# A change to a kernel

A Trainium2 kernel in raw Bass. Each change is traced through the code before it is run; then its result is given, and at the end why.

## The inputs

From the reference program:

~~~python
kernel_name = 'mk_prb_d1_jaxref_r4_186c12'
_drawn_inputs = setup_inputs
def setup_inputs(seed: int=0):
    np.random.seed(seed)
    _w = jnp.asarray
    def _L0_attn_setup():
        import jax, jax.numpy as jnp
        import numpy as np
        B, N, DIM, H = (2, 512, 256, 16)
        DH = DIM // H
        SCALE = DH ** (-0.5)
        def _rotary_emb(n, d, dtype):
            inv_freq = 1.0 / 10000.0 ** (jnp.arange(0, d, 2, dtype=jnp.float32) / d)
            freqs = jnp.outer(jnp.arange(n, dtype=jnp.float32), inv_freq)
            return jnp.concatenate([freqs, freqs], axis=-1).astype(dtype)
        def _rotate_half(x):
            x1, x2 = jnp.split(x, 2, axis=-1)
            return jnp.concatenate([-x2, x1], axis=-1)
        def _apply_rotary(freqs, t):
            return t * jnp.cos(freqs) + _rotate_half(t) * jnp.sin(freqs)
        key = jax.random.key(seed)
        ks = jax.random.split(key, 4)
        x = jax.random.normal(ks[0], (B, N, DIM), dtype=jnp.float32)
        Wq = jax.random.normal(ks[1], (DIM, DIM), dtype=jnp.float32) * DIM ** (-0.5)
        Wkv = jax.random.normal(ks[2], (DIM, DIM), dtype=jnp.float32) * DIM ** (-0.5)
        Wout = jax.random.normal(ks[3], (DIM, DIM), dtype=jnp.float32) * DIM ** (-0.5)
        bout = jnp.zeros((DIM,), dtype=jnp.float32)
        return {'x': x, 'Wq': Wq, 'Wkv': Wkv, 'Wout': Wout, 'bout': bout}
    _L0_attn_in = _L0_attn_setup()
    def _L0_ffn_setup():
        import jax, jax.numpy as jnp
        import numpy as np
        DIM = 256
        HIDDEN = 768
        SCALE = 1.0 / 127.0
        def _dequant(w_int, dtype):
            return w_int.astype(dtype) * jnp.asarray(SCALE, dtype)
        key = jax.random.key(seed)
        k_x, k_g, k_u, k_d = jax.random.split(key, 4)
        x = jax.random.normal(k_x, (4, 512, DIM), dtype=jnp.float32)
        w_gate = jax.random.randint(k_g, (HIDDEN, DIM), -127, 128, dtype=jnp.int32)
        w_up = jax.random.randint(k_u, (HIDDEN, DIM), -127, 128, dtype=jnp.int32)
        w_down = jax.random.randint(k_d, (DIM, HIDDEN), -127, 128, dtype=jnp.int32)
        return {'x': x, 'w_gate': w_gate, 'w_up': w_up, 'w_down': w_down}
    _L0_ffn_in = _L0_ffn_setup()
    _d = {'L0_attn_x': _L0_attn_in['x'], 'L0_attn_Wq': _L0_attn_in['Wq'], 'L0_attn_Wkv': _L0_attn_in['Wkv'], 'L0_attn_Wout': _L0_attn_in['Wout'], 'L0_attn_bout': _L0_attn_in['bout'], 'L0_ffn_w_gate': _L0_ffn_in['w_gate'], 'L0_ffn_w_up': _L0_ffn_in['w_up'], 'L0_ffn_w_down': _L0_ffn_in['w_down']}
    _x0 = _d['L0_attn_x']
    _d['L0_attn_x'] = jax.random.normal(jax.random.fold_in(jax.random.key(seed), 1), (4, 1024, 256), dtype=_x0.dtype)
    del _x0
    return _d
def setup_inputs(seed=0):
    import zlib
    import numpy as np
    out = dict(_drawn_inputs(seed))
    spreads = {'L0_attn_bout': (0.0, 0.8)}
    factors = {'L0_attn_Wq': 8.0, 'L0_attn_Wkv': 8.0, 'L0_attn_Wout': 8.0}
    for name, (base, spread) in spreads.items():
        noise = np.random.default_rng([zlib.crc32(name.encode()), seed]).standard_normal(out[name].shape)
        drawn = base * np.exp(spread * noise) if base else spread * noise
        out[name] = jnp.asarray(drawn.astype(out[name].dtype))
    for name, factor in factors.items():
        out[name] = (out[name] * factor).astype(out[name].dtype)
    return out
~~~

## The kernel

This version passes the check below. Parts that the changes do not touch are left out, as marked.

~~~python
from contextlib import ExitStack
import numpy as np
import concourse.bass as bass
from concourse import mybir
ALU = mybir.AluOpType
ACT = mybir.ActivationFunctionType
AX = mybir.AxisListType
F32 = mybir.dt.float32
BF16 = mybir.dt.bfloat16
FP16 = mybir.dt.float16
I32 = mybir.dt.int32
P = 128
BATCH, SEQ, DIM = 4, 1024, 256
HEADS, DH = 16, 16
HIDDEN = 768
EPS = 1e-5
DEQUANT = 1.0 / 127.0
H_SCALE = 0.25
CHUNK = 512
CT = CHUNK // P
CPB = SEQ // CHUNK
BT = SEQ // P
NCHUNK = BATCH * CPB
KD = DIM // P
KH = HIDDEN // P
HG = HEADS * DH // P
# ... lines 27 to 30 left out
STEPS = BT
NPART = 2
PROD = 3 * DH
MPARTS = 3
ROWS = PROD + MPARTS
# ... lines 36 to 38 left out
LEAD = 12
T_AT = 6
# ... lines 41 to 55 left out
WHOLE = None
TILE_VALUES = {5: (0, WHOLE), 6: (1, 0), 7: (1, 1), 8: (2, 0), 9: (2, 1), 10: (3, 0), 11: (3, 1), 12: (4, WHOLE),
               13: (5, 0), 14: (5, 1), 15: (6, 0), 16: (6, 1), 17: (7, 0), 18: (7, 1)}
# ... lines 59 to 64 stand in the diff
    parts_d = nc.dram_tensor("parts_d", [2, BATCH * HEADS, NPART * DH, SEQ], FP16).ap()
    o_d = nc.dram_tensor("o_d", [BATCH, HG, P, SEQ], F32).ap()
# ... lines 67 to 69 left out
    with ExitStack() as ctx:
        def sb(name, shape, dt):
            return ctx.enter_context(nc.sbuf_tensor(name, shape, dt))
        def sem(name):
            return ctx.enter_context(nc.semaphore(name))
        identf = sb("identf", [P, P], F32)
        identh = sb("identh", [P, P], FP16)
# ... lines 77 to 80 left out
        scale = sb("scale", [P, 2], F32)
        unit_rows = sb("unit_rows", [MPARTS, SEQ], FP16)
        rope_sb = sb("rope_sb", [P, BT, 2, 2, DH], F32)
        wqkv = sb("wqkv", [P, KD, 2 * DIM], F32)
        wo = sb("wo", [P, HG, DIM], F32)
        bias = sb("bias", [P, DIM], F32)
        wg = sb("wg", [P, KD, HIDDEN], FP16)
        wu = sb("wu", [P, KD, HIDDEN], FP16)
        wd = sb("wd", [P, KH, DIM], FP16)
        x_all = sb("x_all", [P, BATCH * BT, DIM], F32)
        v_all = sb("v_all", [P, BATCH * BT, DIM], F32)
        stats = sb("stats", [P, BATCH * BT, 6], F32)
# ... lines 93 to 98 stand in the diff
        def carve(words, dt, pattern=None, **dims):
            a = arena[:, used[0]:used[0] + words]
            used[0] += words
            if dt != F32:
                a = a.bitcast(dt)
            return a.rearrange(pattern, **dims) if pattern else a
        int_g = carve(KD * HIDDEN, I32, "p (k n) -> p k n", k=KD)
        int_u = carve(KD * HIDDEN, I32, "p (k n) -> p k n", k=KD)
# ... lines 107 to 114 stand in the diff
        used[0] = 0
        after_ints = 2 * KD * HIDDEN + KH * DIM
        parts = [carve(NPART * CHUNK // 2, FP16, "p (s n) -> p s n", s=NPART) for _ in range(4)]
        assert used[0] <= after_ints
        gact = [sb(f"gact{i}", [P, CHUNK], F32) for i in range(2)]
        hid = [sb(f"hid{i}", [P, CHUNK], F32) for i in range(3)]
        hh = sb("hh", [P, KH, CHUNK], FP16)
        hl = sb("hl", [P, KH, CHUNK], FP16)
# ... lines 123 to 143 left out
        olast = [carve(HG * CHUNK, F32, "p (g n) -> p g n", g=HG) for _ in range(2)]
        ilast = [carve(HG * CHUNK, F32, "p (g n) -> p g n", g=HG) for _ in range(2)]
# ... lines 146 to 160 stand in the diff
        xl_ready = sem("xl_ready")
        biased = sem("biased")
        proj_done = sem("proj_done")
        rope_read = sem("rope_read")
        rope_done = sem("rope_done")
        v_kept = sem("v_kept")
        wmax_done = sem("wmax_done")
        wsum_done = sem("wsum_done")
# ... lines 169 to 172 left out
        gate_done = sem("gate_done")
        up_done = sem("up_done")
        silu_done = sem("silu_done")
        hid_done = sem("hid_done")
        hh_done = sem("hh_done")
        hl_done = sem("hl_done")
        turned = sem("turned")
        hi_done = sem("hi_done")
        lo_done = sem("lo_done")
        parts_stored = [sem(f"parts_stored{g}") for g in range(4)]
        down_done = sem("down_done")
        y_done = sem("y_done")
# ... lines 185 to 213 left out
        last_divided = sem("last_divided")
# ... lines 215 to 232 stand in the diff
            return n + (n >= TURN_INDEX)
# ... lines 234 to 240 left out
        def _(sp):
            def store_chunk(b, s):
                c = b * CPB + s
                for g in range(4):
                    sp.wait_ge(lo_done, 4 * c + g + 1)
                    for k in range(NPART):
                        dst = parts_d[g // HG, bass.ds((b * HG + g % HG) * HPG, HPG), k * DH:(k + 1) * DH,
                                      s * CHUNK:(s + 1) * CHUNK]
                        sp.dma_start(dst, parts[g][:, k, :]).then_inc(parts_stored[g], 16)
# ... lines 250 to 278 left out
            def load_tile(b, t, k):
# ... lines 280 to 282 left out
                for g in range(HG):
                    src = inv_groups[bass.ds(b, 1), g, :, tok].rearrange("o h n -> (o h) n")
                    sp.dma_start(itile[k][:, g, :], src.unsqueeze(1).to_broadcast((HPG, DH, P))
                                 ).then_inc(tile_in[k], 16)
            def store_res(b, t, n, k):
                if isinstance(n, int) and n >= LOOP_TILES:
                    sp.wait_ge(late_done, n - LOOP_TILES + 1)
                else:
# ... lines 291 to 309 stand in the diff
            for i in range(RING):
# ... lines 311 to 325 stand in the diff
            def slot(p, j, load, rows, tiles):
# ... lines 327 to 373 left out
            for k in range(4):
                two = slice(2 * k, 2 * k + 2)
                sp.wait_ge(last_res, 2 * k + 2)
                sp.dma_start(out_t[BATCH - 1][:, two, :], rlast[:, two, :]).then_inc(last_stored, 16)
            sp.wait_ge(last_stored, 16 * 4)
            for k in range(2):
                sp.wait_ge(res_free[k], 16 * (1 + (BATCH - 1) * BT // 2))
        @block.tensor
# ... lines 382 to 457 stand in the diff
                    pe.wait_ge(exp_done, before)
                pe.transpose(ps[:, turn_bank, 0:P // 2].bitcast(FP16), mparts[slot_of % 2][:, :], identh[:, :]
                             ).then_inc(mturned, 1)
# ... lines 461 to 493 left out
            def maxima(turn, m, h):
                pl, kt = m // STEPS, m % STEPS
                p, ring, k = turn * RING + pl, pl % RING, 2 * kt + h
                n = MAXES * p + k
                if k == 0:
                    pe.wait_ge(stacks_in[ring], 16 * 8 * (turn + pl // RING + 1))
                if not isinstance(n, int) or n >= 2:
                    pe.wait_ge(max_done, n - 1)
                for a in range(2):
                    top = HEAD_ROWS * a
                    mm = pe.matmul(ps[:, 2 * h + a, :], qs[ring][top:top + PROD, kt * P:(kt + 1) * P],
                                   ks[ring][top:top + PROD, h * CHUNK:(h + 1) * CHUNK], start=True, stop=True)
                mm.then_inc(max_scores, 1)
# ... lines 507 to 511 left out
            def step(turn, ls, last_turn=False, tile=None):
# ... lines 513 to 516 left out
                for half in range(2):
# ... lines 518 to 529 left out
                    if block:
                        values(of, pair, *block, tile)
                    if slot == 2 * T_AT and (not last_turn or pl + 1 < RING):
# ... lines 533 to 546 stand in the diff
                for ls in range(FIRST, FIRST + RING * STEPS):
# ... lines 548 to 563 left out
            for t in range(BT):
                pe.wait_ge(last_divided, t // CT + 1)
                for g in range(HG):
                    mm = pe.matmul(ps[:, t, 0:DIM], olast[t // CT][:, g, t % CT * P:(t % CT + 1) * P], wo[:, g, :],
                                   start=(g == 0), stop=(g == HG - 1))
# ... lines 569 to 615 stand in the diff
                s = turn * RING * STEPS + ls
# ... lines 617 to 662 left out
        def _(dve):
            dve.memset(epsb[:, :], EPS).then_inc(var_done, 1)
            def moments(first, n):
                for t in range(first, first + n):
                    if t % CT == 0:
                        dve.wait_ge(x_in[t // CT], 16)
                    dve.bn_stats(stats[:, t, :], x_all[:, t, :]).then_inc(stats_done, 1)
                    if t > first:
                        dve.wait_ge(stats_done, t)
                        dve.bn_aggr(mv[:, t - 1, :], stats[:, t - 1, :]).then_inc(var_done, 1)
                dve.wait_ge(stats_done, t + 1)
                dve.bn_aggr(mv[:, t, :], stats[:, t, :]).then_inc(var_done, 1)
            def inverse(k, a, b):
# ... lines 676 to 705 stand in the diff
                dve.tensor_tensor(b[:, :, :, 0:half], src[:, :, :, half:DH], sin[:, :, :, 0:half], ALU.mult)
                dve.tensor_tensor(b[:, :, :, half:DH], src[:, :, :, 0:half], sin[:, :, :, half:DH], ALU.mult
                                  ).then_inc(rope_read, 1)
            def rotated(c, t):
                if t == 0:
                    dve.wait_ge(turned, 4 * c)
                    dve.wait_ge(v_kept, c)
                dve.wait_ge(rope_read, CT * c + t + 1)
                dve.tensor_tensor(qk[:, t, :], rope_a[t % 2], rope_b[t % 2], ALU.add).then_inc(rope_done, 1)
# ... lines 715 to 755 stand in the diff
                                      apply_absolute_value=True).then_inc(wmax_done, 1)
                dve.wait_ge(wsum_done, 1)
                dve.tensor_scalar(wsum[:, :], ps[:, 7, 0:2], 1e-30, None, ALU.max).then_inc(wsum_done, 1)
                dve.wait_ge(wsum_done, 2)
                dve.reciprocal(ratio[:, 0:1], wsum[:, 0:1]).then_inc(wsum_done, 1)
                dve.wait_ge(wsum_done, 3)
                dve.tensor_tensor(ratio[:, 1:2], ratio[:, 0:1], wsum[:, 1:2], ALU.mult).then_inc(ratio_done, 1)
            def scale_rope():
# ... lines 764 to 786 stand in the diff
                p = turn * RING + pl
                n = MAXES * p + k
                dve.wait_ge(max_scores, n + 1)
                dve.tensor_reduce(negmax[pl % 2][:, h, :, kt], ps[:, 2 * h:2 * h + 2, :],
                                  AX.X, ALU.max, negate=True).then_inc(max_done, 1)
                if k == 0 and not (isinstance(p, int) and p == 0):
                    combine(p - 1, pl - 1)
# ... lines 794 to 806 left out
            def step(turn, ls, last_turn=False):
                m = ls + LEAD
                q = ls // STEPS
                if not last_turn or m < RING * STEPS:
                    maxima(turn, m, 0)
                    maxima(turn, m, 1)
                if last_turn and m == RING * STEPS:
# ... lines 814 to 822 stand in the diff
                for ls in range(FIRST, FIRST + RING * STEPS):
# ... lines 824 to 839 left out
        def _(pool):
# ... lines 841 to 845 left out
            for k, unit in enumerate((1.0 / M_UNIT[0], M_UNIT[0], 1.0 / M_UNIT[1], M_UNIT[1])):
                pool.memset(munit[:, k, :, :], unit)
            for i in range(2):
# ... lines 849 to 864 stand in the diff
                    ins = pool.tensor_copy(vstage[slot % 2][:, a, :, 0:DH], src)
                ins.then_inc(v_staged, 1)
            def split_max(p, slot):
# ... lines 868 to 877 left out
                pool.tensor_tensor(mrest[:, :, :], rm, mwhole[:, :, :], ALU.subtract).then_inc(msplit, 1)
                pool.wait_ge(msplit, n + 3)
                pool.tensor_tensor(mp[:, :, 1, :], mrest[:, :, :], munit[:, 2, :, :], ALU.mult).then_inc(msplit, 1)
                pool.wait_ge(msplit, n + 4)
# ... lines 882 to 887 stand in the diff
            for i in range(2):
                for a in range(2):
# ... lines 890 to 896 stand in the diff
                pool.wait_ge(wout_done, CREDIT + n - 1)
                pool.tensor_tensor(atile[k], otile[k], itile[k], ALU.mult).then_inc(divided, 1)
# ... lines 899 to 933 left out
    cos, sin = np.cos(angle), np.sin(angle) * sign
    scale = np.array([DH ** -0.5, 1.0], np.float32)
    both = np.stack([cos, sin], 1)[:, :, None, :] * scale[None, None, :, None]
    both = both.reshape(BT, P, 2, 2, DH).transpose(1, 0, 2, 3, 4)
# ... lines 938 to 964 left out
~~~

## The check

Each version is built for the chip and then run in the instruction-level simulator with its race detector on. The run must end, and the outputs must be finite and agree with the reference within bounds. A version can fail by a data race, a semaphore race, a deadlock, NaN or inf, wrong values, a read of memory that it has not written, or a refusal by the build. The simulator fills memory that was never written with NaN and refuses most reads of bytes that still belong to an earlier tile.

## Change 1, to the kernel above

~~~diff
--- before.py
+++ after.py
@@ -59,6 +59,10 @@
 PLAIN_VALUES = {4: (0, 0), 5: (0, 1), 6: (1, 0), 7: (1, 1), 8: (2, 0), 9: (2, 1), 10: (3, 0), 11: (3, 1),
                 12: (4, 0), 13: (4, 1), 14: (5, WHOLE), 15: (6, 0), 16: (6, 1), 17: (7, 0), 18: (7, 1)}
 LOOP_TILES = PAIRS - LAG
+PLAIN = NCHUNK - 2
+GATE_BANKS = (6, 0, 2, 6, 0, 2)
+GATE_BANKS_6 = (0, 2, 0, 2, 4, 6)
+GATE_BANKS_7 = (4, 4, 6, 4, 6, 4)
 def build(nc, x, w_q, w_kv, w_out, b_out, w_gate, w_up, w_down, rope, ident, out):
     xt = x.rearrange("b (t p) d -> b p t d", p=P)
     out_t = out.rearrange("b (t p) d -> b p t d", p=P)
@@ -93,6 +97,7 @@
         mv = sb("mv", [P, BATCH * BT, 2], F32)
         std = sb("std", [P, BATCH * BT], F32)
         rstd = sb("rstd", [P, BATCH * BT], F32)
+        shift = sb("shift", [P, BATCH * BT], F32)
         epsb = sb("epsb", [P, 1], F32)
         arena = sb("arena", [P, 15 * 1024], F32)
         used = [0]
@@ -107,8 +112,8 @@
         int_d = carve(KH * DIM, I32, "p (k n) -> p k n", k=KH)
         xn = carve(CT * DIM, F32, "p (t d) -> p t d", t=CT)
         xnT = carve(KD * CHUNK, F32, "p (k n) -> p k n", k=KD)
-        xh = carve(KD * CHUNK // 2, FP16, "p (k n) -> p k n", k=KD)
-        xl = carve(KD * CHUNK // 2, FP16, "p (k n) -> p k n", k=KD)
+        xh = [carve(KD * CHUNK // 2, FP16, "p (k n) -> p k n", k=KD) for _ in range(2)]
+        xl = [carve(KD * CHUNK // 2, FP16, "p (k n) -> p k n", k=KD) for _ in range(2)]
         rope_a = [carve(2 * DIM, F32) for _ in range(2)]
         rope_b = [carve(2 * DIM, F32) for _ in range(2)]
         qk = carve(CT * 2 * DIM, F32, "p (t n) -> p t n", t=CT)
@@ -146,15 +151,20 @@
         rlast = carve(BT * DIM, F32, "p (t d) -> p t d", t=BT)
         assert used[0] <= 15 * 1024
         ps = ctx.enter_context(nc.psum_tensor("ps", [P, 8, CHUNK], F32))
-        consts_in = sem("consts_in")
+        ident_in = sem("ident_in")
+        rope_in = sem("rope_in")
+        bias_in = sem("bias_in")
         wqkv_in = sem("wqkv_in")
-        ints_in = sem("ints_in")
+        ints_in = [sem(f"ints_in{i}") for i in range(3)]
         x_in = [sem(f"x_in{c}") for c in range(NCHUNK)]
-        weights_ready = sem("weights_ready")
+        identh_ready = sem("identh_ready")
+        wg_ready = sem("wg_ready")
+        wud_ready = sem("wud_ready")
         stats_done = sem("stats_done")
         var_done = sem("var_done")
         std_done = sem("std_done")
         rstd_done = sem("rstd_done")
+        shift_done = sem("shift_done")
         xn_ready = sem("xn_ready")
         xT_ready = sem("xT_ready")
         xT_copied = sem("xT_copied")
@@ -215,18 +225,22 @@
         last_res = sem("last_res")
         last_stored = sem("last_stored")
         block = ctx.enter_context(nc.Block())
-        def bank_proj(t):
-            return ps[:, t, :]
-        def bank_gate(j):
-            return ps[:, (4 + 2 * j) % 8, :]
-        def bank_up(j):
-            return ps[:, (5 + 2 * j) % 8, :]
-        def bank_x(k):
-            return ps[:, k, :]
-        def bank_turn(g):
-            return ps[:, 2 + g, :]
-        def bank_down(t):
-            return ps[:, 6 + t // 2, (t % 2) * DIM:(t % 2 + 1) * DIM]
+        def bank_proj(c, t):
+            return ps[:, t if c < NCHUNK - 1 else 4 + t, :]
+        def first_gate_bank(c, j):
+            return (GATE_BANKS if c < PLAIN else GATE_BANKS_6 if c == PLAIN else GATE_BANKS_7)[j]
+        def bank_gate(c, j):
+            return ps[:, first_gate_bank(c, j), :]
+        def bank_up(c, j):
+            return ps[:, first_gate_bank(c, j) + 1, :]
+        def bank_x(c, k):
+            return ps[:, (4 if c < NCHUNK - 1 else 6) + k, :]
+        def bank_turn(c, g):
+            return ps[:, g if c == PLAIN else 4 + g, :]
+        def bank_down(c, t):
+            if c < PLAIN:
+                return ps[:, 4 + t // 2, (t % 2) * DIM:(t % 2 + 1) * DIM]
+            return ps[:, (6 if c == PLAIN else 4) + t % 2, 0:DIM]
         def ring_index(ls, j):
             kt = ls % STEPS
             n = PER_STEP * kt + j
@@ -291,19 +305,22 @@
                     sp.wait_ge(res_done, n + 1)
                 sp.dma_start(out_t[bass.ds(b, 1), :, bass.ds(t, 1), :].rearrange("o p t d -> p (o t d)"),
                              res[k]).then_inc(res_free[k], 16)
-            for c in range(NCHUNK):
+            def load_x(c):
                 sp.dma_start(x_all[:, c * CT:(c + 1) * CT, :],
                              xt[c // CPB][:, c % CPB * CT:(c % CPB + 1) * CT, :]).then_inc(x_in[c], 16)
-                if c == 1:
-                    sp.dma_start(identf[:, :], ident).then_inc(consts_in, 16)
-                    sp.dma_start(bias[:, :], b_out.rearrange("(o n) -> o n", o=1).to_broadcast((P, DIM))
-                                 ).then_inc(consts_in, 16)
-                    sp.dma_start(wqkv[:, :, 0:DIM], w_q.rearrange("(k p) n -> p k n", p=P)).then_inc(wqkv_in, 16)
-                    sp.dma_start(wqkv[:, :, DIM:], w_kv.rearrange("(k p) n -> p k n", p=P)).then_inc(wqkv_in, 16)
-                    sp.dma_start(rope_sb[:, :, :, :, :], rope).then_inc(consts_in, 16)
-                    sp.dma_start(int_g, w_gate.rearrange("(k p) n -> p k n", p=P)).then_inc(ints_in, 16)
-                    sp.dma_start(int_u, w_up.rearrange("(k p) n -> p k n", p=P)).then_inc(ints_in, 16)
-                    sp.dma_start(int_d, w_down.rearrange("(k p) n -> p k n", p=P)).then_inc(ints_in, 16)
+            load_x(0)
+            sp.dma_start(identf[:, :], ident).then_inc(ident_in, 16)
+            sp.dma_start(wqkv[:, :, 0:DIM], w_q.rearrange("(k p) n -> p k n", p=P)).then_inc(wqkv_in, 16)
+            sp.dma_start(wqkv[:, :, DIM:], w_kv.rearrange("(k p) n -> p k n", p=P)).then_inc(wqkv_in, 16)
+            load_x(1)
+            sp.dma_start(rope_sb[:, :, :, :, :], rope).then_inc(rope_in, 16)
+            sp.dma_start(int_g, w_gate.rearrange("(k p) n -> p k n", p=P)).then_inc(ints_in[0], 16)
+            sp.dma_start(int_u, w_up.rearrange("(k p) n -> p k n", p=P)).then_inc(ints_in[1], 16)
+            sp.dma_start(bias[:, :], b_out.rearrange("(o n) -> o n", o=1).to_broadcast((P, DIM))).then_inc(bias_in, 16)
+            load_x(2)
+            sp.dma_start(int_d, w_down.rearrange("(k p) n -> p k n", p=P)).then_inc(ints_in[2], 16)
+            for c in range(3, NCHUNK):
+                load_x(c)
             for g in range(HG):
                 sp.dma_start(wo[:, g, :], w_out[g * P:(g + 1) * P, :]).then_inc(res_free[g], 16)
             sp.wait_ge(units_set, MPARTS)
@@ -311,15 +328,14 @@
                 for a in range(2):
                     top = HEAD_ROWS * a + PROD
                     sp.dma_start(ks[i][top:top + MPARTS, :], unit_rows[:, :]).then_inc(units_in, 16)
-            store_chunk(0, 0)
-            with sp.Fori(0, BATCH - 1) as i:
-                store_chunk(i, 1)
-                store_chunk(i + 1, 0)
+            for c in range(CPB):
+                store_chunk(0, c)
             for g in range(4):
                 sp.wait_ge(parts_stored[g], 16 * NPART * CPB)
             for p in range(2):
                 load_pair(p, p)
-            store_chunk(BATCH - 1, 1)
+            for c in range(CPB, NCHUNK):
+                store_chunk(c // CPB, c % CPB)
             for g in range(4):
                 sp.wait_ge(parts_stored[g], 16 * NPART * NCHUNK)
             load_mrows(0, 0)
@@ -382,76 +398,117 @@
         def _(pe):
             def turn_x(c):
                 pe.wait_ge(xn_ready, c + 1)
+                if c >= 2 and c < NCHUNK - 1:
+                    pe.wait_ge(y_done, CT * (c - 1))
+                if c == NCHUNK - 1:
+                    pe.wait_ge(lo_done, 4 * (c - 1))
                 for k in range(KD):
                     for t in range(CT):
-                        mm = pe.transpose(bank_x(k)[:, t * P:(t + 1) * P], xn[:, t, k * P:(k + 1) * P], identf[:, :])
-                        if isinstance(c, int) and c + k + t == 0:
+                        mm = pe.transpose(bank_x(c, k)[:, t * P:(t + 1) * P], xn[:, t, k * P:(k + 1) * P], identf[:, :])
+                        if c + k + t == 0:
                             mm.then_inc(wout_done, CREDIT)
                     mm.then_inc(xT_ready, 1)
             def project(c):
                 pe.wait_ge(xT_copied, 2 * KD * (c + 1))
-                pe.wait_ge(lo_done, 4 * c)
+                if c == NCHUNK - 1:
+                    pe.wait_ge(y_done, CT * (c - 1))
                 for t in range(CT):
+                    if c >= 1 and c < NCHUNK - 1 and t % 2 == 0:
+                        pe.wait_ge(silu_done, KH * (c - 1) + 5 + t // 2)
+                        pe.wait_ge(hid_done, KH * (c - 1) + 5 + t // 2)
                     for k in range(KD):
-                        mm = pe.matmul(bank_proj(t), xnT[:, k, t * P:(t + 1) * P], wqkv[:, k, :],
+                        mm = pe.matmul(bank_proj(c, t), xnT[:, k, t * P:(t + 1) * P], wqkv[:, k, :],
                                        start=(k == 0), stop=(k == KD - 1))
                     mm.then_inc(proj_done, 1)
-            def gate_up(c):
-                pe.wait_ge(xl_ready, KD * (c + 1))
-                for j in range(KH):
-                    for which, w, bank, done in ((0, wg, bank_gate(j), gate_done), (1, wu, bank_up(j), up_done)):
-                        if j == 1 and which == 0:
-                            pe.wait_ge(y_done, CT * c)
-                        if j == 2:
-                            pe.wait_ge(rope_read, CT * c + 1 + which)
-                        if j == 3:
-                            pe.wait_ge(rope_read, CT * c + 3 + which)
-                        if j >= 4:
-                            pe.wait_ge((silu_done, hid_done)[which], KH * c + j - 3)
-                        n = 0
-                        for k in range(KD):
-                            for xp in (xh, xl):
-                                mm = pe.matmul(bank, w[:, k, j * P:(j + 1) * P], xp[:, k, :],
-                                               start=(n == 0), stop=(n == 2 * KD - 1))
-                                n += 1
-                        mm.then_inc(done, 1)
+            def gate_up(c, j):
+                if j == 0:
+                    pe.wait_ge(xl_ready, KD * (c + 1))
+                if c == 0 and j == 0:
+                    pe.wait_ge(wg_ready, 1)
+                    pe.wait_ge(wud_ready, 1)
+                if c < PLAIN:
+                    if j == 0 and c:
+                        pe.wait_ge(lo_done, 4 * c)
+                    if j in (1, 2):
+                        pe.wait_ge(rope_read, CT * c + 2 * j)
+                    if j >= 3:
+                        pe.wait_ge(silu_done, KH * c + j - 2)
+                        pe.wait_ge(hid_done, KH * c + j - 2)
+                elif c == PLAIN:
+                    if j in (0, 1):
+                        pe.wait_ge(lo_done, 4 * c + 2 * (j + 1))
+                    if j in (2, 3):
+                        pe.wait_ge(silu_done, KH * c + j - 1)
+                        pe.wait_ge(hid_done, KH * c + j - 1)
+                    if j in (4, 5):
+                        pe.wait_ge(lo_done, 4 * (c + 1) + 2 * (j - 3))
+                else:
+                    if j == 2:
+                        pe.wait_ge(y_done, CT * c)
+                    else:
+                        back = {0: -1, 1: 1, 3: 2, 4: 3, 5: 4}[j]
+                        pe.wait_ge(silu_done, KH * c + back)
+                        pe.wait_ge(hid_done, KH * c + back)
+                for which, w, bank, done in ((0, wg, bank_gate(c, j), gate_done), (1, wu, bank_up(c, j), up_done)):
+                    n = 0
+                    for k in range(KD):
+                        for xp in (xh[c % 2], xl[c % 2]):
+                            mm = pe.matmul(bank, w[:, k, j * P:(j + 1) * P], xp[:, k, :],
+                                           start=(n == 0), stop=(n == 2 * KD - 1))
+                            n += 1
+                    mm.then_inc(done, 1)
             def turn_qk(c):
+                pe.wait_ge(rope_done, CT * (c + 1))
                 for g in range(4):
-                    if g == 0:
-                        pe.wait_ge(rope_done, CT * (c + 1))
-                    pe.wait_ge((silu_done, hid_done)[g % 2], KH * c + 4 + g // 2)
+                    if c < PLAIN and g == 0:
+                        pe.wait_ge(xT_copied, 2 * KD * (c + 2))
+                    if c < PLAIN and g == 2:
+                        pe.wait_ge(silu_done, KH * c + 4)
+                        pe.wait_ge(hid_done, KH * c + 4)
                     for t in range(CT):
-                        mm = pe.transpose(bank_turn(g)[:, t * P:(t + 1) * P], qk[:, t, g * P:(g + 1) * P], identf[:, :])
+                        mm = pe.transpose(bank_turn(c, g)[:, t * P:(t + 1) * P], qk[:, t, g * P:(g + 1) * P], identf[:, :])
                     mm.then_inc(turned, 1)
-            def down(c):
-                pe.wait_ge(hh_done, KH * (c + 1))
-                pe.wait_ge(hl_done, KH * (c + 1))
-                for t in range(CT):
-                    for n in range(2 * KH):
-                        hp = (hh, hl)[n // KH]
-                        mm = pe.matmul(bank_down(t), hp[:, n % KH, t * P:(t + 1) * P], wd[:, n % KH, :],
-                                       start=(n == 0), stop=(n == 2 * KH - 1))
-                    mm.then_inc(down_done, 1)
-            def chunk(c, last):
-                project(c)
-                gate_up(c)
-                if not last:
-                    pe.wait_ge(hid_done, KH * c + 3)
-                    turn_x(c + 1)
-                turn_qk(c)
-                down(c)
-            pe.wait_ge(consts_in, 48)
+            def down(c, t):
+                if t == 0:
+                    pe.wait_ge(wud_ready, 2)
+                    pe.wait_ge(hh_done, KH * (c + 1))
+                    pe.wait_ge(hl_done, KH * (c + 1))
+                    if c < PLAIN:
+                        pe.wait_ge(lo_done, 4 * c + 2)
+                if c >= PLAIN and t >= 2:
+                    pe.wait_ge(y_done, CT * c + t - 1)
+                for n in range(2 * KH):
+                    hp = (hh, hl)[n // KH]
+                    mm = pe.matmul(bank_down(c, t), hp[:, n % KH, t * P:(t + 1) * P], wd[:, n % KH, :],
+                                   start=(n == 0), stop=(n == 2 * KH - 1))
+                mm.then_inc(down_done, 1)
+            pe.wait_ge(ident_in, 16)
             turn_x(0)
             pe.wait_ge(wqkv_in, 32)
             pe.wait_ge(ones_set, 1)
             pe.wait_ge(wmax_done, 2)
             pe.matmul(ps[:, 7, 0:2], onesf[:, :], wmax[:, :], start=True, stop=True).then_inc(wsum_done, 1)
-            pe.wait_ge(weights_ready, 4)
-            chunk(0, False)
-            with pe.Fori(0, BATCH - 1) as i:
-                for s in (1, 2):
-                    chunk(i * CPB + s, False)
-            chunk(NCHUNK - 1, True)
+            for c in range(PLAIN):
+                project(c)
+                if c:
+                    for t in range(CT):
+                        down(c - 1, t)
+                if c == 0:
+                    pe.wait_ge(wsum_done, 2)
+                for j in range(KH):
+                    gate_up(c, j)
+                    if j == 2:
+                        turn_x(c + 1)
+                turn_qk(c)
+            project(PLAIN)
+            for t in range(CT):
+                down(PLAIN - 1, t)
+            turn_x(NCHUNK - 1)
+            turn_qk(PLAIN)
+            project(NCHUNK - 1)
+            for j in range(3):
+                gate_up(PLAIN, j)
+            turn_qk(NCHUNK - 1)
             def turn_max(p, slot_of, before=None):
                 pe.wait_ge(msplit_done, p + 1)
                 if before is not None:
@@ -533,14 +590,50 @@
                         turn_max(p + 1, pl + 1, PER_STEP * (STEPS * p + T_AT))
                     if more and not long:
                         maxima(turn, m, half)
+            def unit(n):
+                maxima(0, n // 2, n % 2)
             pe.wait_ge(units_in, 16 * 2 * RING)
+            pe.wait_ge(identh_ready, 1)
+            c, d = PLAIN, NCHUNK - 1
+            gate_up(c, 3)
+            pe.wait_ge(hid_done, KH * c + 3)
+            pe.wait_ge(silu_done, KH * c + 3)
+            unit(0)
+            gate_up(c, 4)
+            pe.wait_ge(hid_done, KH * c + 4)
+            pe.wait_ge(silu_done, KH * c + 4)
+            unit(1)
+            gate_up(c, 5)
+            unit(2)
+            gate_up(d, 0)
+            unit(3)
+            for t in range(CT):
+                down(c, t)
+                unit(4 + t)
+            gate_up(d, 1)
+            unit(8)
+            gate_up(d, 2)
+            unit(9)
+            unit(10)
+            gate_up(d, 3)
+            unit(11)
+            unit(12)
+            gate_up(d, 4)
+            unit(13)
+            unit(14)
+            gate_up(d, 5)
+            unit(15)
+            unit(16)
+            unit(17)
+            for t in range(CT):
+                down(d, t)
+                unit(18 + t)
+                if t == 2:
+                    pe.wait_ge(silu_done, KH * d + 5)
+                    turn_max(0, 0)
+            for n in range(18 + CT, 2 * LEAD):
+                unit(n)
             pe.wait_ge(y_done, CT * NCHUNK)
-            pe.wait_ge(lo_done, 4 * NCHUNK)
-            for m in range(LEAD):
-                if m == T_AT + LEAD - STEPS:
-                    turn_max(0, 0)
-                for h in range(2):
-                    maxima(0, m, h)
             for ls in range(FIRST):
                 step(0, ls)
             with pe.Fori(0, TILES_FROM) as i:
@@ -569,47 +662,86 @@
                 mm.then_inc(wout_done, 1)
         @block.scalar
         def _(act):
+            def roots(a, b):
+                act.wait_ge(var_done, b + 1)
+                act.activation(std[:, a:b], mv[:, a:b, 1], ACT.Sqrt, bias=epsb[:, 0:1]).then_inc(std_done, 1)
+            def normalise(c):
+                act.wait_ge(shift_done, {0: 1, 1: 2}.get(c, 2 + c // 2))
+                if c:
+                    act.wait_ge(xT_ready, KD * c)
+                for t in range(CT):
+                    n = c * CT + t
+                    ins = act.activation(xn[:, t, :], x_all[:, n, :], ACT.Identity, scale=rstd[:, n:n + 1],
+                                         bias=shift[:, n:n + 1])
+                ins.then_inc(xn_ready, 1)
             def copy_x(c):
                 for k in range(KD):
                     act.wait_ge(xT_ready, KD * c + k + 1)
-                    act.activation(xnT[:, k, :], bank_x(k), ACT.Copy).then_inc(xT_copied, 1)
-                    act.activation(xh[:, k, :], bank_x(k), ACT.Copy).then_inc(xT_copied, 1)
+                    if c and k == 0:
+                        act.wait_ge(proj_done, CT * c)
+                        act.wait_ge(xl_ready, KD * c)
+                    act.activation(xnT[:, k, :], bank_x(c, k), ACT.Copy).then_inc(xT_copied, 1)
+                    act.activation(xh[c % 2][:, k, :], bank_x(c, k), ACT.Copy).then_inc(xT_copied, 1)
             def silu(c, j):
                 act.wait_ge(gate_done, KH * c + j + 1)
                 act.wait_ge(hid_done, KH * c + max(j - 1, 0))
-                act.activation(gact[j % 2][:, :], bank_gate(j), ACT.Silu, scale=DEQUANT).then_inc(silu_done, 1)
+                act.activation(gact[j % 2][:, :], bank_gate(c, j), ACT.Silu, scale=DEQUANT).then_inc(silu_done, 1)
             def high(c, j):
                 if j == 0:
                     act.wait_ge(down_done, CT * c)
                 act.wait_ge(hid_done, KH * c + j + 1)
                 act.activation(hh[:, j, :], hid[j % 3][:, :], ACT.Copy).then_inc(hh_done, 1)
-            def chunk(c, last):
-                for j in range(KH):
-                    silu(c, j)
-                    if j >= 1:
-                        high(c, j - 1)
-                high(c, KH - 1)
-                if isinstance(c, int) and c == 0:
-                    roots(BT, BATCH * BT)
-                if not last:
-                    copy_x(c + 1)
+            def high_qk(c):
+                if c == 0:
+                    act.wait_ge(wud_ready, 2)
                 for g in range(4):
                     act.wait_ge(turned, 4 * c + g + 1)
                     act.wait_ge(parts_stored[g], 16 * NPART * c)
-                    act.activation(parts[g][:, 0, :], bank_turn(g), ACT.Copy).then_inc(hi_done, 1)
-            def roots(a, b):
-                act.wait_ge(var_done, b + 1)
-                act.activation(std[:, a:b], mv[:, a:b, 1], ACT.Sqrt, bias=epsb[:, 0:1]).then_inc(std_done, 1)
-            roots(0, BT)
+                    act.activation(parts[g][:, 0, :], bank_turn(c, g), ACT.Copy).then_inc(hi_done, 1)
+            roots(0, CT)
+            normalise(0)
+            roots(CT, 2 * CT)
             act.wait_ge(ratio_done, 1)
             act.activation(scale[:, 0:1], ratio[:, 1:2], ACT.Sqrt, scale=4.0).then_inc(root_done, 1)
-            act.wait_ge(weights_ready, 4)
             copy_x(0)
-            chunk(0, False)
-            with act.Fori(0, BATCH - 1) as i:
-                for s in (1, 2):
-                    chunk(i * CPB + s, False)
-            chunk(NCHUNK - 1, True)
+            for c in range(PLAIN):
+                if c:
+                    high_qk(c - 1)
+                normalise(c + 1)
+                silu(c, 0)
+                silu(c, 1)
+                high(c, 0)
+                silu(c, 2)
+                high(c, 1)
+                copy_x(c + 1)
+                for j in range(3, KH):
+                    high(c, j - 1)
+                    silu(c, j)
+                high(c, KH - 1)
+                if c < 3:
+                    roots(2 * CT * (c + 1), 2 * CT * (c + 2))
+            high_qk(PLAIN - 1)
+            normalise(NCHUNK - 1)
+            copy_x(NCHUNK - 1)
+            high_qk(PLAIN)
+            c, d = PLAIN, NCHUNK - 1
+            silu(c, 0)
+            silu(c, 1)
+            high(c, 0)
+            high(c, 1)
+            silu(c, 2)
+            high(c, 2)
+            high_qk(d)
+            silu(c, 3)
+            for j in range(4, KH):
+                silu(c, j)
+                high(c, j - 1)
+            silu(d, 0)
+            high(c, KH - 1)
+            for j in range(1, KH):
+                high(d, j - 1)
+                silu(d, j)
+            high(d, KH - 1)
             def exps(turn, ls, tile=None, last_turn=False):
                 p = turn * RING + ls // STEPS
                 kt = ls % STEPS
@@ -676,30 +808,16 @@
                 dve.wait_ge(std_done, k + 1)
                 dve.reciprocal(rstd[:, a:b], std[:, a:b]).then_inc(rstd_done, 1)
                 dve.wait_ge(rstd_done, k + 1)
-            moments(0, BT)
-            inverse(0, 0, BT)
-            dve.wait_ge(consts_in, 48)
-            def normalise(turn, first):
-                for t in range(CT):
-                    n = turn * BT + first * CT + t
-                    ins = dve.tensor_scalar(xn[:, t, :], x_all[:, bass.ds(n, 1), :].rearrange("p o d -> p (o d)"),
-                                            mv[:, bass.ds(n, 1), 0:1].rearrange("p o d -> p (o d)"),
-                                            rstd[:, bass.ds(n, 1)],
-                                            ALU.subtract, ALU.mult)
-                ins.then_inc(xn_ready, 1)
-                dve.wait_ge(xn_ready, turn * CPB + first + 1)
-                for t in range(CT):
-                    n = turn * BT + first * CT + t
-                    row = x_all[:, bass.ds(n, 1), :].rearrange("p o d -> p (o d)")
-                    dve.tensor_tensor(row, row, bias[:, :], ALU.add).then_inc(biased, 1)
-            def rotate(c, s, t):
+                dve.scalar_tensor_tensor(shift[:, a:b], mv[:, a:b, 0], -1.0, rstd[:, a:b], ALU.mult, ALU.mult
+                                         ).then_inc(shift_done, 1)
+            def rotate(c, t):
                 dve.wait_ge(proj_done, CT * c + t + 1)
                 dve.wait_ge(rope_scaled, 2)
-                src = bank_proj(t).rearrange("p (o h d) -> p o h d", o=2, d=DH)
+                src = bank_proj(c, t).rearrange("p (o h d) -> p o h d", o=2, d=DH)
                 a = rope_a[t % 2].rearrange("p (o h d) -> p o h d", o=2, d=DH)
                 b = rope_b[t % 2].rearrange("p (o h d) -> p o h d", o=2, d=DH)
-                cos = rope_sb[:, s % CPB * CT + t, 0, :, :].unsqueeze(2).to_broadcast((P, 2, HEADS, DH))
-                sin = rope_sb[:, s % CPB * CT + t, 1, :, :].unsqueeze(2).to_broadcast((P, 2, HEADS, DH))
+                cos = rope_sb[:, c % CPB * CT + t, 0, :, :].unsqueeze(2).to_broadcast((P, 2, HEADS, DH))
+                sin = rope_sb[:, c % CPB * CT + t, 1, :, :].unsqueeze(2).to_broadcast((P, 2, HEADS, DH))
                 half = DH // 2
                 dve.wait_ge(rope_done, CT * c + max(t - 1, 0))
                 dve.tensor_tensor(a, src, cos, ALU.mult)
@@ -715,41 +833,35 @@
             def low_x(c):
                 for k in range(KD):
                     dve.wait_ge(xT_copied, 2 * KD * c + 2 * k + 2)
-                    dve.tensor_tensor(xl[:, k, :], xnT[:, k, :], xh[:, k, :], ALU.subtract).then_inc(xl_ready, 1)
-            def chunk(turn, s, last):
-                c = turn * CPB + s
+                    dve.tensor_tensor(xl[c % 2][:, k, :], xnT[:, k, :], xh[c % 2][:, k, :], ALU.subtract
+                                      ).then_inc(xl_ready, 1)
+            def gated(c, j):
+                dve.wait_ge(silu_done, KH * c + j + 1)
+                dve.wait_ge(up_done, KH * c + j + 1)
+                dve.wait_ge(hh_done, KH * c + max(j - 2, 0))
+                dve.wait_ge(hl_done, KH * c + max(j - 2, 0))
+                dve.scalar_tensor_tensor(hid[j % 3][:, :], bank_up(c, j), DEQUANT * H_SCALE, gact[j % 2][:, :],
+                                         ALU.mult, ALU.mult).then_inc(hid_done, 1)
+            def low_qk(c):
+                for g in range(4):
+                    dve.wait_ge(hi_done, 4 * c + g + 1)
+                    dve.tensor_tensor(parts[g][:, 1, :], bank_turn(c, g), parts[g][:, 0, :], ALU.subtract
+                                      ).then_inc(lo_done, 1)
+            def add_ffn(c, t):
+                dve.wait_ge(down_done, CT * c + (t // 2 * 2 + 2 if c < PLAIN else t + 1))
+                if t == 0:
+                    dve.wait_ge(biased, CT * (c + 1))
+                row = x_all[:, c * CT + t, :]
+                dve.scalar_tensor_tensor(row, bank_down(c, t), DEQUANT / H_SCALE, row, ALU.mult, ALU.add
+                                         ).then_inc(y_done, 1)
+            def rope_chunk(c):
                 for t in range(CT):
-                    rotate(c, s, t)
+                    rotate(c, t)
                     if t >= 1:
                         rotated(c, t - 1)
+                    if c == NCHUNK - 1 and t == 2:
+                        gated(PLAIN, 0)
                 rotated(c, CT - 1)
-                if not last:
-                    dve.wait_ge(xT_ready, KD * (c + 1))
-                    normalise(turn, s + 1)
-                for j in range(KH):
-                    dve.wait_ge(silu_done, KH * c + j + 1)
-                    dve.wait_ge(up_done, KH * c + j + 1)
-                    dve.wait_ge(hh_done, KH * c + max(j - 2, 0))
-                    dve.wait_ge(hl_done, KH * c + max(j - 2, 0))
-                    dve.scalar_tensor_tensor(hid[j % 3][:, :], bank_up(j), DEQUANT * H_SCALE, gact[j % 2][:, :],
-                                             ALU.mult, ALU.mult).then_inc(hid_done, 1)
-                    if isinstance(c, int) and c == 0:
-                        moments(BT + 4 * j, 4)
-                if isinstance(c, int) and c == 0:
-                    inverse(1, BT, BATCH * BT)
-                if not last:
-                    low_x(c + 1)
-                for g in range(4):
-                    dve.wait_ge(hi_done, 4 * c + g + 1)
-                    dve.tensor_tensor(parts[g][:, 1, :], bank_turn(g), parts[g][:, 0, :], ALU.subtract
-                                      ).then_inc(lo_done, 1)
-                for t in range(CT):
-                    dve.wait_ge(down_done, CT * c + t // 2 * 2 + 2)
-                    if t == 0:
-                        dve.wait_ge(biased, CT * (c + 1))
-                    row = x_all[:, bass.ds(turn * BT + s * CT + t, 1), :].rearrange("p o d -> p (o d)")
-                    dve.scalar_tensor_tensor(row, bank_down(t), DEQUANT / H_SCALE, row, ALU.mult, ALU.add
-                                             ).then_inc(y_done, 1)
             def balance():
                 for o in range(2):
                     dve.tensor_reduce(wmax[:, o:o + 1], wqkv[:, :, o * DIM:(o + 1) * DIM], AX.XY, ALU.max,
@@ -764,23 +876,48 @@
                 dve.wait_ge(root_done, 1)
                 dve.reciprocal(scale[:, 1:2], scale[:, 0:1]).then_inc(scale_done, 1)
                 dve.wait_ge(scale_done, 1)
+                dve.wait_ge(rope_in, 16)
                 for o in range(2):
                     table = rope_sb[:, :, :, o, :]
                     dve.tensor_scalar(table, table, scale[:, o:o + 1], None, ALU.mult).then_inc(rope_scaled, 1)
-            dve.tensor_copy(identh[:, :], identf[:, :]).then_inc(weights_ready, 1)
-            normalise(0, 0)
+            moments(0, CT)
+            inverse(0, 0, CT)
+            moments(CT, CT)
+            inverse(1, CT, 2 * CT)
+            dve.wait_ge(ident_in, 16)
+            dve.tensor_copy(identh[:, :], identf[:, :]).then_inc(identh_ready, 1)
             dve.wait_ge(wqkv_in, 32)
             balance()
             scale_rope()
-            dve.wait_ge(ints_in, 48)
-            for w, i in ((wg, int_g), (wu, int_u), (wd, int_d)):
-                dve.tensor_copy(w[:, :, :], i).then_inc(weights_ready, 1)
             low_x(0)
-            chunk(0, 0, False)
-            with dve.Fori(0, BATCH - 1) as i:
-                for s in (1, 2):
-                    chunk(i, s, False)
-            chunk(BATCH - 1, 1, True)
+            dve.wait_ge(ints_in[0], 16)
+            dve.tensor_copy(wg[:, :, :], int_g).then_inc(wg_ready, 1)
+            for c in range(PLAIN):
+                if c:
+                    low_qk(c - 1)
+                rope_chunk(c)
+                if c:
+                    for t in range(CT):
+                        add_ffn(c - 1, t)
+                if c < 3:
+                    moments(2 * CT * (c + 1), 2 * CT)
+                for j in range(3):
+                    gated(c, j)
+                low_x(c + 1)
+                for j in range(3, KH):
+                    gated(c, j)
+                if c < 3:
+                    inverse(c + 2, 2 * CT * (c + 1), 2 * CT * (c + 2))
+            low_qk(PLAIN - 1)
+            rope_chunk(PLAIN)
+            for t in range(CT):
+                add_ffn(PLAIN - 1, t)
+            low_x(NCHUNK - 1)
+            low_qk(PLAIN)
+            rope_chunk(NCHUNK - 1)
+            gated(PLAIN, 1)
+            gated(PLAIN, 2)
+            low_qk(NCHUNK - 1)
             def maxima(turn, m, h):
                 pl, kt = m // STEPS, m % STEPS
                 k = 2 * kt + h
@@ -814,9 +951,40 @@
                     combine(PAIRS - 1, RING - 1)
                 if ls % STEPS == INV_AT and (q or not isinstance(turn, int)):
                     invert(turn * RING + q - 1, q - 1)
-            for m in range(LEAD):
-                maxima(0, m, 0)
-                maxima(0, m, 1)
+            def unit(n):
+                maxima(0, n // 2, n % 2)
+            c, d = PLAIN, NCHUNK - 1
+            gated(c, 3)
+            unit(0)
+            gated(c, 4)
+            unit(1)
+            gated(c, 5)
+            unit(2)
+            unit(3)
+            gated(d, 0)
+            for t in range(CT):
+                unit(4 + t)
+                add_ffn(c, t)
+            unit(8)
+            gated(d, 1)
+            unit(9)
+            gated(d, 2)
+            unit(10)
+            unit(11)
+            gated(d, 3)
+            unit(12)
+            unit(13)
+            gated(d, 4)
+            unit(14)
+            unit(15)
+            gated(d, 5)
+            unit(16)
+            unit(17)
+            for t in range(CT):
+                unit(18 + t)
+                add_ffn(d, t)
+            for n in range(18 + CT, 2 * LEAD):
+                unit(n)
             for ls in range(FIRST):
                 step(0, ls)
             with dve.Fori(0, TURNS) as i:
@@ -849,16 +1017,38 @@
                 ins = pool.memset(mparts[i][:, :], 0.0)
             ins.then_inc(divided, CREDIT)
             pool.wait_ge(divided, CREDIT)
-            def chunk(c):
-                for j in range(KH):
-                    pool.wait_ge(hh_done, KH * c + j + 1)
-                    pool.tensor_tensor(hl[:, j, :], hid[j % 3][:, :], hh[:, j, :], ALU.subtract).then_inc(hl_done, 1)
+            for w, of, i in ((wu, int_u, 1), (wd, int_d, 2)):
+                pool.wait_ge(ints_in[i], 16)
+                pool.tensor_copy(w[:, :, :], of).then_inc(wud_ready, 1)
+            pool.wait_ge(bias_in, 16)
+            def low_hid(c, j):
+                pool.wait_ge(hh_done, KH * c + j + 1)
+                if j == 0:
+                    pool.wait_ge(down_done, CT * c)
+                pool.tensor_tensor(hl[:, j, :], hid[j % 3][:, :], hh[:, j, :], ALU.subtract).then_inc(hl_done, 1)
             def keep_values(c):
                 pool.wait_ge(rope_done, CT * (c + 1))
-                pool.tensor_copy(v_all[:, bass.ds(c * CT, CT), :], qk[:, :, DIM:2 * DIM]).then_inc(v_kept, 1)
-            with pool.Fori(0, NCHUNK) as c:
+                pool.tensor_copy(v_all[:, c * CT:(c + 1) * CT, :], qk[:, :, DIM:2 * DIM]).then_inc(v_kept, 1)
+            def add_bias(c):
+                pool.wait_ge(xn_ready, c + 1)
+                for t in range(CT):
+                    row = x_all[:, c * CT + t, :]
+                    pool.tensor_tensor(row, row, bias[:, :], ALU.add).then_inc(biased, 1)
+            for c in range(PLAIN):
+                add_bias(c)
                 keep_values(c)
-                chunk(c)
+                for j in range(KH):
+                    low_hid(c, j)
+            add_bias(PLAIN)
+            keep_values(PLAIN)
+            add_bias(NCHUNK - 1)
+            for j in range(3):
+                low_hid(PLAIN, j)
+            keep_values(NCHUNK - 1)
+            for j in range(3, KH):
+                low_hid(PLAIN, j)
+            for j in range(KH):
+                low_hid(NCHUNK - 1, j)
             def stage_values(p, batch, slot, pair):
                 for a in range(2):
                     src = v_all[:, bass.ds(batch * BT, BT), bass.ds(pair * 2 * DH + a * DH, DH)]
@@ -882,6 +1072,7 @@
                 pool.tensor_tensor(mwhole[:, :, :], mp[:, :, 1, :], munit[:, 3, :, :], ALU.mult).then_inc(msplit, 1)
                 pool.wait_ge(msplit, n + 5)
                 pool.tensor_tensor(mp[:, :, 2, :], mrest[:, :, :], mwhole[:, :, :], ALU.subtract).then_inc(msplit_done, 1)
+            split_max(0, 0)
             pool.wait_ge(y_done, CT * NCHUNK)
             for g in range(4):
                 pool.wait_ge(parts_stored[g], 16 * NPART * NCHUNK)
@@ -890,7 +1081,6 @@
                     pool.tensor_copy(vstage[i][:, a, :, DH:2 * DH], scale[:, 1:2].unsqueeze(2).to_broadcast((P, BT, DH))
                                      ).then_inc(ones_set, 1)
             pool.wait_ge(ones_set, 5)
-            split_max(0, 0)
             stage_values(0, 0, 0, 0)
             def divide(n, k):
                 pool.wait_ge(tile_in[k], 16 * (1 + HG) * ((n - k) // 2 + 1))
~~~

### Trace

1. The hunks, in order.
- Constants: PLAIN=6 and three gate bank tables.
- SBUF: `shift` is added and `xh`, `xl` become pairs in the arena.
- Semaphores: `consts_in`, `ints_in`, `weights_ready` are split, `shift_done` is added.
- Bank functions now depend on c.
- SP: loads reordered, stores unrolled, and the loads of pairs 0 and 1 follow chunks 0 and 1.
- PE: new waits, `down(c-1)` delayed by a chunk, score maxima interleaved with chunks 6 and 7.
- ACT takes normalisation. DVE gets `shift`, `gated`, `add_ffn`. Pool takes the wu and wd casts, the bias add and an earlier `split_max(0, 0)`.

2. Arena. Three integer blocks take 4608 words, xn and xnT 2048, xh 2×512, xl 2×512, rope_a and rope_b 2048, qk 2048: 12800 of 15360. The printed front part fits. `parts` covers words 0 to 2047, so it overlays int_g and part of int_u. ACT's `high_qk(0)` waits `wud_ready` 2. It also waits `turned`, which PE raises after gates that waited `wg_ready` 1. Both casts have therefore read their integers.

3. Startup. Does `shift` see finished data? `roots(0, CT)` waits var_done 5 (one memset, four aggregates) and gives std_done 1. `inverse(0)` waits that, then rstd_done 1, then writes shift. Ranges follow as 0–4, 4–8, 8–16, 16–24, 24–32, with k=0..4. `normalise(c)` waits 1, 2, 3, 3, 4, 4, 5, 5, which matches those ranges. The stats_done waits in `moments` rely on global t, and the calls cover t contiguously. Per-partition scale and bias operands for ACTIVATE are legal by the Trainium skill's ScalarE page.

4. Banks, chunk 0. turn_x uses 4,5, project 0–3, and the balance matmul uses 7. Gate 0 goes to 6,7 after wsum_done 2, raised by DVE's read of bank 7. Gate 1 (0,1) waits rope_read 2, gate 2 (2,3) rope_read 4. Gates 3, 4, 5 wait silu and hid 1, 2, 3, the previous users of their banks. turn_x(1) reuses 4,5, already copied (xT_copied 4 was waited by project). turn_qk(0) at 4,5 waits xT_copied 8. At 6,7 it waits silu and hid 4, which is gate 3.

5. Banks, chunk 1 and the middle. project(1) waits silu and hid 5 before banks 0,1 and 6 before 2,3. down(0) on 4,5 waits lo_done 2, so turn banks 4 and 5 are read. gate_up(1,0) on 6,7 waits lo_done 4. turn_x(2) waits y_done 4, after add_ffn(0). Two down tiles share a bank, but `add_ffn` waits for both (2, 2, 4, 4), and t1's start only clears bits after t0's sum is complete, so the PSUM page's zero-region rule does no harm. Chunk 5 repeats this: turn_x(6) waits y_done 20.

6. Banks, chunks 6 and 7. turn_x(7) on 6,7 waits lo_done 24, the last reader of turn(5). turn_qk(6) on 0–3 waits rope_done 28, after the projections were read. project(7) on 4–7 waits xT_copied 32 and y_done 24. Gates of 6: j0 on 0,1 lo_done 26; j1 on 2,3 lo_done 28; j2 silu/hid 37; j3 38; j4 on 4,5 lo_done 30; j5 on 6,7 lo_done 32. turn_qk(7) on 4–7 waits rope_done 32. All prior readers are covered.

7. Can maxima hit live FFN banks? Even units use 0,1 and odd use 2,3. unit(0) follows waits for hid and silu 39, which are gate 2 in 0,1. unit(1) follows 40, gate 3 in 2,3. Later units wait `max_done` n-1. Gates of 7 are on 4,4,6,4,6,4: j0 waits 41 (chunk 6 j4), j1 43, j2 y_done 28 after down(6), j3 44, j4 45, j5 46. down(6) on 6,7 waits hh 42, and t=2,3 wait y_done 25, 26. down(7) on 4,5 waits hh 48 and y_done 29, 30. The turn bank's number is in left-out lines. The silu 47 wait concerns chunk 7's gate 4, whose pair is 6,7, and hh 48 implies hid 48, so either of those banks would be free.

8. Buffers. xh[c%2] is rewritten two chunks later. copy_x(c) waits an xT_ready that PE raises after gate_up(c-2) ended, PE matmuls completing in order by the TensorE page. xnT waits proj_done 4c and xl_ready 2c. xn waits xT_ready 2c. hh and hl wait down_done 4c at j=0. hid uses hh and hl at j-2, and gact hid at j-1. qk's rewrite waits turned 4c and v_kept c. `parts` waits parts_stored 32c, two 16-counts per chunk, with no later store in flight before that wait. Pool's bias add waits xn_ready c+1, and add_ffn waits biased 4(c+1).

9. Does the new order lock? In chunk 1, ACT runs high_qk(0) first. PE's turn_qk(0) needs only rope_done 4, xT_copied 8 and silu/hid 4, all earlier. DVE's low_x(1) before gated(0,3) needs copy_x(1), which ACT issues after silu 2 and high 1. PE's turn_x(1) comes before gate 3. At the tail, PE gate_up(6,2) needs hid 37, which DVE gives inside rope_chunk(7) at t=2. That needs project(7) and silu(6,0). ACT's high(6,1) needs gated(6,1), after rope_chunk(7). v_kept 7 comes from Pool before low_hid(6). Nothing loops back.

10. Interleaved tail. DVE's gated(7,0) before unit 4 needs gate_up(7,0), issued by PE before unit 3. PE down(6,2) needs add_ffn(6,0), after DVE unit 4, which PE issued after down(6,0). PE gate_up(7,2) needs y_done 28, given before DVE unit 8. gate_up(7,3) needs gated(7,1), between DVE units 8 and 9. gate_up(7,5) needs gated(7,3), before DVE unit 12, while PE has issued 14. Unit numbers rise alike on both sides.

11. turn_max(0,0) after PE unit 20 needs split_max(0,0). DVE combine(0) comes with unit 16, and Pool has only the low_hid calls before it. Its operand `identh` is covered by identh_ready. Pairs 0 and 1 cover m up to 11, loaded from batch 0, whose stores were waited (parts_stored 64).

12. Weighing. Riskiest is unit(0) and unit(1) entering banks still used by chunk 6, closed by the hid/silu waits 39 and 40. What remains uncertain is unprinted: where the maxima scratch lies and the turn bank. On the printed lines a pass is the forecast.

Verdict before the run: it passes the check (chance of passing: 84 in 100).

### Result

The version passed the check. It also gave the right result on a Trainium2 chip.

## Why change 1 passed

A near version failed with a data race:

~~~text
PsumBankConflict: PSUM bank conflict (core 0): DVE READ(ps) and the earlier PE WRITE(ps) both use PSUM bank 6, partitions 0-31, and nothing orders them: the earlier instruction is PE instruction #923 and engine DVE is only synchronized with PE instructions through #911.
Prior Instruction I-2180 :  PE Matmult out=[dt.float32@ps_set+3328:[[4096, 128], [1, 256]]] in=[dt.float16@wd_set+1280:[[1536, 128], [1, 256]], dt.float16@hl_set+2688:[[3072, 128], [1, 128]]] start_tensor_calc=False stop_tensor_calc=True tile_size=(128, 128) tile_position=(0, 0)  update:S[down_done]++1
[cut]
~~~

From that version to this one:

~~~diff
--- before.py
+++ after.py
@@ -239,5 +239,7 @@
             return ps[:, g if c == PLAIN else 4 + g, :]
         def bank_down(c, t):
-            return ps[:, (6 if c == PLAIN else 4) + t // 2, (t % 2) * DIM:(t % 2 + 1) * DIM]
+            if c < PLAIN:
+                return ps[:, 4 + t // 2, (t % 2) * DIM:(t % 2 + 1) * DIM]
+            return ps[:, (6 if c == PLAIN else 4) + t % 2, 0:DIM]
         def ring_index(ls, j):
             kt = ls % STEPS
@@ -474,4 +476,6 @@
                     if c < PLAIN:
                         pe.wait_ge(lo_done, 4 * c + 2)
+                if c >= PLAIN and t >= 2:
+                    pe.wait_ge(y_done, CT * c + t - 1)
                 for n in range(2 * KH):
                     hp = (hh, hl)[n // KH]
~~~

The tightest place is the down projection of chunks 6 and 7. There `add_ffn` waits `down_done` for only t+1 tiles (`t // 2 * 2 + 2 if c < PLAIN else t + 1`), so DVE reads tile t while PE may already be writing tile t+1.

In the near version `bank_down` packed tiles 0 and 1, and likewise tiles 2 and 3, as two column halves of one bank. Its message names a PE matmul that writes a 256-column output at `ps_set+3328`: 3328 = 6·512 + 256, the second half of bank 6. It updates `down_done`, and a DVE read of bank 6 is ordered only through an earlier PE instruction. The bank, the half and the operand `hl_set+2688` (5·512 + 128, tile 1) make that matmul the last of `down(6, 1)`; the DVE read of bank 6 that does not wait for it is `add_ffn(6, 0)`.

The passing version returns `ps[:, (6 if c == PLAIN else 4) + t % 2, 0:DIM]`, so consecutive tiles use different banks. Tiles 2 and 3 return to the banks of tiles 0 and 1 behind `pe.wait_ge(y_done, CT * c + t - 1)`: 25 and 26 for chunk 6, 29 and 30 for chunk 7. Chunks below 6 keep packed halves, but there DVE waits for both tiles of a pair.

The deciding rule is in the message and in the Trainium skill's PSUM page: two engines' accesses are kept apart by bank and quadrant, not by address.

The trace in hindsight. Steps 5 and 7 decided it: step 5 noted that early chunks wait for pairs, "(2, 2, 4, 4)", and step 7 that "t=2,3 wait y_done 25, 26". Step 7 did not set the late chunks' t+1 wait beside the alternating banks, so the sharpest risk was closed only in part. Step 12 named another access as riskiest, units 0 and 1.

Step 11's "combine(0) comes with unit 16" holds on the printed lines: DVE's `maxima` reaches `combine(p - 1, pl - 1)` for pair 0 when k is 0 and p is 1, and with STEPS 8 that is unit 16.

Left-out lines: step 7's turn bank and step 11's combine body. The pass settles the doubt about the turn bank for the simulator; the chip gave the right result too.

To carry over. When a change lets one engine read a PSUM tile before its neighbour tile is finished, check whether the two share a bank and quadrant, and which wait guards each return to a bank.
